# A change to a kernel

A Trainium2 kernel in raw Bass. Each change is traced through the code before it is run; then its result is given, and at the end why.

## The inputs

From the reference program:

~~~python
kernel_name = 'mk_conv_seq_d2_conv_nhwc256_4ca787'
~~~

The reference program's inputs, by name, type and shape:

~~~text
x: float32 [4, 64, 256, 256]
L0_conv_z: float32 [1, 256, 33]
L0_conv_Xw1: float32 [33, 64]
L0_conv_Xb1: float32 [64]
L0_conv_Xw2: float32 [64, 64]
L0_conv_Xb2: float32 [64]
L0_conv_Xw3: float32 [64, 64]
L0_conv_Xb3: float32 [64]
L0_conv_Xwo: float32 [64, 64]
L0_conv_Xfreq: float32 [1, 64]
L0_conv_Yw1: float32 [33, 64]
L0_conv_Yb1: float32 [64]
L0_conv_Yw2: float32 [64, 64]
L0_conv_Yb2: float32 [64]
L0_conv_Yw3: float32 [64, 64]
L0_conv_Yb3: float32 [64]
L0_conv_Ywo: float32 [64, 64]
L0_conv_Yfreq: float32 [1, 64]
L0_conv_bias: float32 [64]
L1_conv_weights: float32 [64, 256, 256]
L1_conv_gamma: float32 [64]
L1_conv_beta: float32 [64]
~~~

## The kernel

This version passes the check below. Parts that the changes do not touch are left out, as marked.

~~~python
import math
from contextlib import ExitStack
import concourse.bass as bass
import numpy as np
from concourse import mybir
F32 = mybir.dt.float32
F32R = mybir.dt.float32r
ALU = mybir.AluOpType
ACT = mybir.ActivationFunctionType
P = 128
BLOCKS = 2
SIDE = P * BLOCKS
EMB = 33
ORDER = 64
PAD = P + SIDE
BN_EPS = 1e-5
COL_ZT, COL_W1 = 0, SIDE
COL_BIAS, COL_FREQ = COL_W1 + P, COL_W1 + P + 3
COL_W2, COL_W3, COL_WO = (COL_FREQ + 1 + i * P for i in range(3))
COL_DECAY = COL_WO + P
COL_CHAN = COL_DECAY + SIDE
ROUND_MAGIC = 1.5 * 2.0 ** 23
TWO_PI_BELOW = float(np.nextafter(np.float32(2.0 * math.pi), np.float32(0.0)))
WARM_FIRST, WARM_LAYER, WARM_TOEPLITZ = 3, 3, 28
UNROLL = 8
LOAD_AHEAD = 4
LAG_T = 1
LAG_W, LAG_U, LAG_Z, LAG_RED = 2, 2, 3, 4
LAG_MEAN = 6
LAG_SPREAD, LAG_TOTAL, LAG_POWER, LAG_NORM = 7, 8, 9, 10
LAG_LOAD_XT, LAG_LOAD_T, LAG_LOAD_W, LAG_LOAD_X = 1, 3, 3, 5
LAG_STORE = LOAD_AHEAD + LAG_NORM + 1
END_STEPS = 1
class Step:
    def __init__(self, body, place):
        self.body, self.place = body, place
    def static(self):
        return isinstance(self.body, int)
    def number(self, offset=0):
        return self.body * UNROLL + (self.place + offset)
    def channel(self, offset=0):
        return self.body * (UNROLL // 2) + (self.place // 2 + offset)
    def trail(self, lag):
        return Step(self.body, self.place - lag)
    def first_of_channel(self):
        return self.place % 2 == 0
    def half(self):
        return self.place % 2
    def slot(self, n):
        return self.place % n
    def ring(self, n):
        return self.place // 2 % n
    def turn(self, n):
        return self.body * (UNROLL // (2 * n)) + (self.place // 2 // n + 1)
def run_steps(engine, pairs, fill, last_lag, stage):
    for s in range(fill):
        stage(Step(s // UNROLL, s % UNROLL))
    with engine.Fori(fill // UNROLL, pairs // UNROLL) as body:
        for place in range(UNROLL):
            stage(Step(body, place))
    for s in range(pairs, pairs + last_lag + 1):
        stage(Step(s // UNROLL, s % UNROLL))
def build(nc, x, xt, wt, params, out):
    CH, IMGS = xt.shape[0], xt.shape[2]
    PAIR = IMGS // 2
    PAIRS = CH * 2
    assert IMGS == 4 and PAIRS % UNROLL == 0
    GROUPS = IMGS * BLOCKS
    XR = 4
    NPARAM = params.shape[1]
    def active(st):
        return not st.static() or 0 <= st.number() < PAIRS
    def starts(st):
        return st.first_of_channel() and active(st)
    def ending(st, count):
        return st.static() and PAIRS - count <= st.number() < PAIRS
    def last_pair(st):
        return st.static() and st.number() == PAIRS - 1
    def second_pair(st):
        return st.static() and st.number() == 1
    def wait(eng, sem, st, offset):
        if not st.static() or st.number(offset) > 0:
            eng.wait_ge(sem, st.number(offset))
    def wait_chan(eng, sem, st, offset):
        if not st.static() or st.channel(offset) > 0:
            eng.wait_ge(sem, st.channel(offset))
    with ExitStack() as ctx:
        def sb(name, shape, dt=F32):
            return ctx.enter_context(nc.sbuf_tensor(name, shape, dt))
        def ps(name, shape):
            return ctx.enter_context(nc.psum_tensor(name, shape, F32))
        def sem(name):
            return ctx.enter_context(nc.semaphore(name))
        pad_dram = nc.dram_tensor("filters_padded", [2, CH, PAD], F32, kind="Internal")
        own_dram = nc.dram_tensor("partition_moments", [XR, 2 * P], F32, kind="Internal")
        par = sb("par", [P, NPARAM])
        freq_turns = sb("freq_turns", [P, 1])
        ones = sb("ones", [P, P], F32R)
# ... lines 99 to 102 left out
        xl = sb("xl", [P, 4, PAIR, SIDE], F32R)
        toep_whole = sb("toep_whole", [P, XR, 2, SIDE])
        toep = sb("toep", [P, 2, 2, 2, SIDE], F32R)
        uh = sb("uh", [P, 2, BLOCKS, PAIR, SIDE], F32R)
        ul = sb("ul", [P, 2, BLOCKS, PAIR, SIDE], F32R)
        z_sb = sb("z_sb", [P, XR, 2, BLOCKS, PAIR, SIDE])
        out_sb = sb("out_sb", [P, 2, BLOCKS, PAIR, SIDE])
        zh = sb("zh", [P, 2, BLOCKS, PAIR, SIDE], F32R)
        zl = sb("zl", [P, 2, BLOCKS, PAIR, SIDE], F32R)
        w_sb = sb("w_sb", [P, 2, BLOCKS, SIDE])
        wh = sb("wh", [P, 2, BLOCKS, SIDE], F32R)
        wl = sb("wl", [P, 2, BLOCKS, SIDE], F32R)
        products = sb("products", [P, 2, BLOCKS, PAIR, SIDE], mybir.dt.bfloat16)
        red = sb("red", [P, XR, GROUPS])
        stat = sb("stat", [P, XR, GROUPS, 6])
        own = sb("own", [P, XR, 2])
# ... lines 119 to 121 left out
        var_sum = sb("var_sum", [P, 2, 1])
        last_moment = sb("last_moment", [P, 2, 1])
        neg_mean = sb("neg_mean", [P, XR, 1])
        dev = sb("dev", [P, XR, 1])
        spacer = sb("spacer", [P, 1])
        veps = sb("veps", [P, XR, 1])
        rstd = sb("rstd", [P, XR, 1])
        gain = sb("gain", [P, XR, 1])
        offset = sb("offset", [P, XR, 1])
        shift = sb("shift", [P, XR, GROUPS])
        early = [z_sb[:, i].rearrange("p c k b w -> p (c k b w)") for i in range(XR)]
        filt = early[2][:, 0:PAD]
        arg, turns, part, hid = (early[3][:, i * SIDE:(i + 1) * SIDE] for i in range(4))
        HALVES = [slice(P * i, P * (i + 1)) for i in range(2)]
        ps_u = ps("ps_u", [P, BLOCKS, PAIR, SIDE])
        ps_z = ps("ps_z", [P, BLOCKS, PAIR, SIDE])
        ps_c = ps("ps_c", [P, BLOCKS, PAIR, SIDE])
        ps_avg = ps("ps_avg", [P, 2, 3])
        first_landed = sem("first_landed")
        weights_landed = sem("weights_landed")
        rest_landed = sem("rest_landed")
        const_ready = sem("const_ready")
        layer_done = sem("layer_done")
        reduced = sem("reduced")
# ... lines 146 to 166 left out
        bn_ready = sem("bn_ready")
        red_ready = sem("red_ready")
        shifted = sem("shifted")
        mean_in = sem("mean_in")
        averaged = sem("averaged")
        neg_mean_ready = sem("neg_mean_ready")
# ... lines 173 to 175 left out
        var_sum_ready = sem("var_sum_ready")
        totals_ready = sem("totals_ready")
        veps_ready = sem("veps_ready")
        rstd_ready = sem("rstd_ready")
        dev_ready = sem("dev_ready")
        moment_in = sem("moment_in")
        gain_ready = sem("gain_ready")
        offset_ready = sem("offset_ready")
        shift_ready = sem("shift_ready")
        norm_done = sem("norm_done")
        last_done = sem("last_done")
        last_done_act = sem("last_done_act")
        last_shift = sem("last_shift")
        stored = [sem(f"stored{h}") for h in range(2)]
        def chan_value(kind, st):
            return par[:, bass.ds(st.channel(COL_CHAN + kind * CH), 1)]
        def z_parts(zs):
            if last_pair(zs):
                return uh[:, 0], ul[:, 0]
            return zh[:, zs.slot(2)], zl[:, zs.slot(2)]
        def u_bank(us):
            return ps_c if second_pair(us) else ps_u
        block = ctx.enter_context(nc.Block())
        @block.sync
        def _(sp):
            for start, end, landed in ((0, COL_W2, first_landed), (COL_W2, COL_DECAY, weights_landed),
                                       (COL_DECAY, NPARAM, rest_landed)):
                sp.dma_start(par[:, start:end], params[:, start:end]).then_inc(landed, 16)
            def load_xt(m, slot):
                sp.dma_start(xt_sb[:, slot, :, :, :].rearrange("p b k h -> p (b k h)"),
                             xt[m, :, :, :, :].rearrange("p b k h -> p (b k h)"))\
                    .then_inc(xt_landed[slot], 16)
# ... lines 208 to 211 left out
            def load_w(m, slot):
                sp.dma_start(w_sb[:, slot, :, :].rearrange("p k w -> p (k w)"),
                             wt[m, :, :, :].rearrange("p k w -> p (k w)"))\
                    .then_inc(w_landed[slot], 16)
            def load_toeplitz(m, slot):
                src = bass.AP(pad_dram, m * PAD + 1, [[1, P], [CH * PAD, 2], [1, SIDE]])
                sp.dma_start(toep_whole[:, slot, :, :], src).then_inc(t_landed[slot], 16)
            load_xt(0, 0)
            load_w(0, 0)
            load_xt(1, 1)
            sp.wait_ge(filt_ready, 1)
            sp.dma_start(pad_dram[:, :, :].rearrange("f c n -> (f c) n"), filt[:, :])\
                .then_inc(filt_stored, 16)
            sp.wait_ge(filt_stored, 16)
            def stage(st):
                done = st.trail(LAG_STORE)
                if active(done):
                    m, h = done.channel(), done.half()
                    normed = z_sb[:, done.ring(XR), h] if ending(done, 4) else out_sb[:, h]
                    if ending(done, 2):
                        for k in range(BLOCKS):
                            sp.wait_ge(last_done, BLOCKS * h + k + 1)
                            if h == 1:
                                sp.wait_ge(last_done_act, k + 1)
                            sp.dma_start(out[m, :, h, k, :, :].rearrange("p b w -> p (b w)"),
                                         normed[:, k].rearrange("p b w -> p (b w)"))\
                                .then_inc(stored[h], 16)
                    else:
                        wait(sp, norm_done, done, 1)
                        sp.dma_start(out[m, :, h, :, :, :].rearrange("p k b w -> p (k b w)"),
                                     normed.rearrange("p k b w -> p (k b w)"))\
                            .then_inc(stored[h], 16)
                ts = st.trail(LAG_LOAD_T)
                if starts(ts):
                    wait(sp, u_done, ts, -2 * XR + 2)
                    load_toeplitz(ts.channel(), ts.ring(XR))
                ws = st.trail(LAG_LOAD_W)
                if starts(ws) and not (ws.static() and ws.channel() < 1):
                    wait_chan(sp, wl_ready, ws, -1)
                    load_w(ws.channel(), ws.ring(2))
                xs = st.trail(LAG_LOAD_X)
                if active(xs):
                    wait(sp, z_ready, xs, -3)
                    load_x(xs.channel(), xs.half(), xs.slot(4))
                ts = st.trail(LAG_LOAD_XT)
                if starts(ts) and not (ts.static() and ts.channel() < 2):
                    wait(sp, u_done, ts, -2 * XR + 2)
                    load_xt(ts.channel(), ts.ring(XR))
            run_steps(sp, PAIRS, 2 * UNROLL, LAG_STORE, stage)
            for h in range(2):
                sp.wait_ge(stored[h], 16 * (CH - 1 + BLOCKS))
        @block.gpsimd
        def _(pool):
            nc.gpsimd.memset(filt[:, 0:P], 0.0).then_inc(const_ready, 1)
            nc.gpsimd.memset(ones[:, :].bitcast(F32), 1.0 / P).then_inc(const_ready, 1)
            nc.gpsimd.memset(minus_half[:, :], -0.5).then_inc(const_ready, 1)
            nc.gpsimd.memset(everyone[:, :, 2 * P:2 * P + 2], P * BN_EPS).then_inc(const_ready, 1)
            pool.wait_ge(const_ready, 4)
            def shift_means(ms):
                r = ms.ring(XR)
                wait(pool, red_ready, ms, 2)
                wait(pool, bn_ready, ms, 2)
                means = stat[:, r].rearrange("p g (h s) -> p g h s", h=2)[:, :, :, 1]
                nc.gpsimd.tensor_tensor(means, means, red[:, r].unsqueeze(2).broadcast_to([P, GROUPS, 2]),
                                        ALU.add).then_inc(shifted, 1)
            def inverse_deviation(vs):
                r = vs.ring(XR)
                wait_chan(pool, veps_ready, vs, 1)
                nc.gpsimd.tensor_tensor(rstd[:, r], veps[:, r], minus_half[:, :], ALU.pow).then_inc(rstd_ready, 1)
            def stage(st):
                ms = st.trail(LAG_MEAN)
                if starts(ms) and not ending(ms, 4):
                    shift_means(ms)
                ts = st.trail(LAG_T)
                if starts(ts):
                    t = ts.ring(2)
                    wait_chan(pool, th_ready, ts, 1)
                    nc.gpsimd.tensor_tensor(toep[:, t, :, 1], toep_whole[:, ts.ring(XR)],
                                            toep[:, t, :, 0].bitcast(F32), ALU.subtract)\
                        .then_inc(tl_ready, 1)
                if active(st):
                    wait(pool, xh_ready, st, 1)
                    r, h = st.ring(XR), st.half()
                    nc.gpsimd.tensor_tensor(xl[:, st.slot(4)], xt_sb[:, r, PAIR * h:PAIR * (h + 1), 0],
                                            xh[:, st.slot(4)].bitcast(F32), ALU.subtract)\
                        .then_inc(xl_ready, 1)
                ws = st.trail(LAG_W)
                if starts(ws):
                    r = ws.ring(2)
                    wait_chan(pool, wh_ready, ws, 1)
                    nc.gpsimd.tensor_tensor(wl[:, r], w_sb[:, r], wh[:, r].bitcast(F32),
                                            ALU.subtract).then_inc(wl_ready, 1)
                vs = st.trail(LAG_POWER)
                if starts(vs) and not ending(vs, 6):
                    inverse_deviation(vs)
                zs = st.trail(LAG_Z)
                if active(zs):
                    wait(pool, zh_ready, zs, 1)
                    r, h = zs.ring(XR), zs.half()
                    high, low = z_parts(zs)
                    nc.gpsimd.tensor_tensor(low, z_sb[:, r, h], high.bitcast(F32), ALU.subtract)\
                        .then_inc(zl_ready, 1)
            run_steps(pool, PAIRS, 2 * UNROLL, LAG_MEAN - 3, stage)
            inverse_deviation(Step(0, PAIRS - 6))
            shift_means(Step(0, PAIRS - 4))
            inverse_deviation(Step(0, PAIRS - 4))
            shift_means(Step(0, PAIRS - 2))
            inverse_deviation(Step(0, PAIRS - 2))
        @block.scalar
        def _(act):
            for layer in range(3):
                for i, half in enumerate(HALVES):
                    act.wait_ge(reduced, 6 * layer + 6 + i)
                    nc.scalar.activation(hid[:, half], part[:, half], ACT.Sin, scale=TWO_PI_BELOW)\
                        .then_inc(hid_ready, 1)
            def stage(st):
                if active(st):
                    r, h = st.ring(XR), st.half()
                    if h == 0:
                        act.wait_ge(xt_landed[r], st.turn(XR) * 16)
                    wait(act, u_done, st, -3)
                    nc.scalar.activation(xh[:, st.slot(4)], xt_sb[:, r, PAIR * h:PAIR * (h + 1), 0],
                                         ACT.Copy).then_inc(xh_ready, 1)
# ... lines 335 to 342 left out
                if starts(ws):
                    r = ws.ring(2)
                    act.wait_ge(w_landed[r], ws.turn(2) * 16)
                    wait(act, c_done, ws, -2)
                    nc.scalar.activation(wh[:, r], w_sb[:, r], ACT.Copy).then_inc(wh_ready, 1)
                us = st.trail(LAG_U)
                if active(us):
                    wait(act, u_done, us, 1)
                    wait(act, y_done, us, -1)
                    nc.scalar.activation(uh[:, us.slot(2)], u_bank(us)[:, :, :, :], ACT.Copy)\
                        .then_inc(uh_ready, 1)
                no = st.trail(LAG_NORM)
                if starts(no) and not ending(no, 2):
                    r = no.ring(XR)
                    wait_chan(act, offset_ready, no, 1)
                    nc.scalar.activation(shift[:, r], red[:, r], ACT.Identity, bias=offset[:, r],
                                         scale=gain[:, r]).then_inc(shift_ready, 1)
                if active(no) and not ending(no, 2):
                    if no.first_of_channel():
                        wait_chan(act, shift_ready, no, 1)
                    r, h = no.ring(XR), no.half()
                    to = out_sb[:, h]
                    if ending(no, 4):
                        to = z_sb[:, r, h]
                    elif not no.static() or no.channel() > 0:
                        act.wait_ge(stored[h], no.channel() * 16)
                    for k in range(BLOCKS):
                        for b in range(PAIR):
                            g = (h * BLOCKS + k) * PAIR + b
                            last = nc.scalar.activation(to[:, k, b], z_sb[:, r, h, k, b], ACT.Identity,
                                                        bias=shift[:, r, g:g + 1], scale=gain[:, r])
                    last.then_inc(norm_done, 1)
                ms = st.trail(LAG_MEAN)
                if starts(ms) and not ending(ms, 4):
                    r = ms.ring(XR)
                    wait_chan(act, mean_in, ms, 1)
                    nc.scalar.dma_start(own_dram[r:r + 1, :].rearrange("o (p n) -> (o p) n", n=2), own[:, r])\
                        .then_inc(gathered, 16)
                ss = st.trail(LAG_SPREAD)
                if starts(ss) and not ending(ss, 4):
                    act.wait_ge(gathered, ss.channel(1) * 16)
                    nc.scalar.dma_start(everyone[:, ss.ring(2), 0:2 * P],
                                        bass.AP(own_dram, ss.ring(XR) * 2 * P, [[0, P], [1, 2 * P]]))\
                        .then_inc(spread[ss.ring(2)], 16)
                zs = st.trail(LAG_Z)
                if active(zs):
                    wait(act, z_ready, zs, 1)
                    if last_pair(zs):
                        wait(act, y_done, zs, 0)
                    else:
                        wait(act, c_done, zs, -1)
                    r, h = zs.ring(XR), zs.half()
                    nc.scalar.activation(z_parts(zs)[0], z_sb[:, r, h], ACT.Copy).then_inc(zh_ready, 1)
            run_steps(act, PAIRS, 2 * UNROLL, LAG_NORM, stage)
            act.wait_ge(last_shift, 1)
            r = (CH - 1) % XR
            for k in range(BLOCKS):
                rows = z_sb[:, r, 1, k, PAIR - 1]
                g = (BLOCKS + k) * PAIR + PAIR - 1
                nc.scalar.activation(rows, rows, ACT.Identity, bias=shift[:, r, g:g + 1],
                                     scale=gain[:, r]).then_inc(last_done_act, 1)
        @block.tensor
        def _(pe):
            def mm(o, a, b, start, stop):
                return nc.tensor.matmul(o, a, b, start=start, stop=stop)
            def keep_warm(count):
                for _ in range(count):
                    mm(ps_c[:, 0], ones[:, :], ones[:, :].unsqueeze(1).broadcast_to([P, SIDE * PAIR // P, P]), True, True)
            pe.wait_ge(const_ready, 4)
            keep_warm(WARM_FIRST)
            pe.wait_ge(first_landed, 16)
            for i, half in enumerate(HALVES):
                mm(ps_u[:, i, 0, 0:P], par[0:EMB, COL_W1:COL_W1 + P],
                   par[0:EMB, COL_ZT + half.start:COL_ZT + half.stop], True, True).then_inc(layer_done, 1)
            pe.wait_ge(weights_landed, 16)
            for layer, col in enumerate((COL_W2, COL_W3, COL_WO)):
                keep_warm(WARM_LAYER)
# ... lines 420 to 425 left out
            def product_y(zs):
                wait(pe, ul_ready, zs, 1)
                wait(pe, z_ready, zs, 0)
                s, t = zs.slot(2), zs.ring(2)
                for a in range(BLOCKS):
                    for h in range(a + 1):
                        cols = slice(P * (a - h), P * (a - h + 1))
                        t_h, t_l = toep[:, t, 0, 0, cols], toep[:, t, 0, 1, cols]
                        mm(ps_z[:, a], t_h, uh[:, s, h], h == 0, False)
                        mm(ps_z[:, a], t_h, ul[:, s, h], False, False)
                        last = mm(ps_z[:, a], t_l, uh[:, s, h], False, h == a)
                last.then_inc(y_done, 1)
            def product_c(cs, bank, blocks=range(BLOCKS)):
                wait_chan(pe, wl_ready, cs, 1)
                wait(pe, zl_ready, cs, 1)
                w = cs.ring(2)
                high, low = z_parts(cs)
                for a in blocks:
                    for k in range(BLOCKS):
                        w_h, w_l = wh[:, w, k, P * a:P * (a + 1)], wl[:, w, k, P * a:P * (a + 1)]
                        mm(bank[:, a], w_h, high[:, k], k == 0, False)
                        mm(bank[:, a], w_h, low[:, k], False, False)
                        last = mm(bank[:, a], w_l, high[:, k], False, k == BLOCKS - 1)
                if BLOCKS - 1 in blocks:
                    last.then_inc(c_done, 1)
            def stage(st):
                us = st.trail(LAG_U)
                if active(us):
                    r, t = us.ring(XR), us.ring(2)
                    if us.first_of_channel():
                        wait_chan(pe, tl_ready, us, 1)
                    wait(pe, xl_ready, us, 1)
                    if not second_pair(us):
                        wait(pe, ul_ready, us, 0)
                    s = us.slot(4)
                    for h in range(BLOCKS):
                        rows = slice(P * h, P * (h + 1))
                        for b in range(PAIR):
                            o = u_bank(us)[:, h, b, :]
                            mm(o, xh[:, s, b, rows], toep[:, t, 1, 0, :], True, False)
                            mm(o, xh[:, s, b, rows], toep[:, t, 1, 1, :], False, False)
                            mm(o, xl[:, s, b, rows], toep[:, t, 1, 0, :], False, False)
                            last = mm(o[:, P:SIDE], xt_sb[:, r, PAIR * us.half() + b, 1, rows],
                                      toep_whole[:, r, 1, 0:P], False, True)
                    last.then_inc(u_done, 1)
                zs = st.trail(LAG_Z)
                if active(zs):
                    product_y(zs)
                cs = st.trail(LAG_RED)
                if st.static() and st.number() >= PAIRS:
                    late = Step(0, PAIRS - 4)
                    wait(pe, red_ready, late, 0)
                    product_c(late, ps_c, [st.number() - PAIRS])
                elif active(cs):
                    wait(pe, red_ready, cs, 0)
                    product_c(cs, ps_c)
            run_steps(pe, PAIRS, UNROLL, END_STEPS, stage)
            end = [Step(0, i) for i in range(PAIRS - 3, PAIRS)]
            def average_first(m):
                pe.wait_ge(mean_in, m + 1)
                mm(ps_avg[:, m % 2, 0:2], ones[:, :].bitcast(F32), own[:, m % XR], True, True).then_inc(averaged, 1)
            def average_moment(m):
                pe.wait_ge(moment_in, m - (CH - 2) + 1)
                mm(ps_avg[:, m % 2, 2:3], ones[:, :].bitcast(F32), last_moment[:, m % 2], True, True)\
                    .then_inc(averaged, 1)
            product_y(end[2])
            product_c(end[0], ps_u)
            pe.wait_ge(red_ready, PAIRS - 3)
            product_c(end[1], ps_c)
            pe.wait_ge(red_ready, PAIRS - 2)
            product_c(end[2], ps_u, [0])
            average_first(CH - 2)
            product_c(end[2], ps_u, [1])
            average_moment(CH - 2)
            average_first(CH - 1)
            average_moment(CH - 1)
        @block.vector
        def _(dve):
            dve.wait_ge(first_landed, 16)
            nc.vector.tensor_scalar(freq_turns[:, :], par[:, COL_FREQ:COL_FREQ + 1], 1.0 / (2.0 * math.pi),
                                    None, ALU.mult).then_inc(reduced, 1)
            for layer in range(3):
                for i, half in enumerate(HALVES):
                    dve.wait_ge(layer_done, 2 * layer + 1 + i)
                    dve.wait_ge(reduced, 6 * layer + 1 + i)
                    nc.vector.tensor_scalar(arg[:, half], ps_u[:, i, 0, 0:P],
                                            par[:, COL_BIAS + layer:COL_BIAS + layer + 1],
                                            freq_turns[:, 0:1], ALU.add, ALU.mult).then_inc(reduced, 1)
                for i, half in enumerate(HALVES):
                    dve.wait_ge(reduced, 6 * layer + 2 + i)
# ... lines 516 to 529 left out
            def totals(vs):
                e, r = vs.ring(2), vs.ring(XR)
                dve.wait_ge(spread[e], vs.turn(2) * 16)
                everyones = everyone[:, e].rearrange("p (n two) -> p two n", two=2)
                nc.vector.bn_stats(mean_stat[:, e], everyones[:, 0, 0:P]).then_inc(mean_stat_ready, 1)
                nc.vector.tensor_reduce(var_sum[:, e], everyones[:, 1, :], mybir.AxisListType.X, ALU.add)\
                    .then_inc(var_sum_ready, 1)
                wait_chan(dve, mean_stat_ready, vs, 1)
                nc.vector.memset(spacer[:, :], 0.0)
                nc.vector.bn_aggr(mean_var[:, e], mean_stat[:, e]).then_inc(totals_ready, 1)
                wait_chan(dve, totals_ready, vs, 1)
                wait_chan(dve, var_sum_ready, vs, 1)
                nc.vector.tensor_scalar(veps[:, r], var_sum[:, e], 1.0 / P, mean_var[:, e, 1:2],
                                        ALU.mult, ALU.add).then_inc(veps_ready, 1)
                nc.vector.tensor_scalar(neg_mean[:, r], mean_var[:, e, 0:1], -1.0, None, ALU.mult)\
                    .then_inc(neg_mean_ready, 1)
            def gain_and_offset(vs):
                r = vs.ring(XR)
                wait_chan(dve, neg_mean_ready, vs, 1)
                wait_chan(dve, rstd_ready, vs, 1)
                nc.vector.tensor_scalar(gain[:, r], rstd[:, r], chan_value(1, vs), None, ALU.mult)\
                    .then_inc(gain_ready, 1)
                wait_chan(dve, gain_ready, vs, 1)
                nc.vector.tensor_scalar(offset[:, r], neg_mean[:, r], gain[:, r], chan_value(2, vs),
                                        ALU.mult, ALU.add).then_inc(offset_ready, 1)
            def mean_of_partition(ms):
                r = ms.ring(XR)
                wait_chan(dve, shifted, ms, 1)
                nc.vector.memset(spacer[:, :], 0.0)
                nc.vector.bn_aggr(own[:, r], stat[:, r].rearrange("p g s -> p (g s)"))\
                    .then_inc(mean_in, 1)
            def whole_z(zs):
                r, h = zs.ring(XR), zs.half()
                dve.wait_ge(x_landed[zs.slot(4)], zs.turn(2) * 16)
                wait(dve, norm_done, zs, 1 - 2 * XR)
                wait(dve, y_done, zs, 1)
                nc.vector.scalar_tensor_tensor(
                    out=z_sb[:, r, h].rearrange("p k b w -> p (k b w)"),
                    in0=x_sb[:, zs.slot(4)].rearrange("p k b w -> p (k b w)"),
                    scalar=chan_value(0, zs), in1=ps_z[:, :, :, :].rearrange("p k b w -> p (k b w)"),
                    op0=ALU.mult, op1=ALU.add).then_inc(z_ready, 1)
            def reduce_rows(cs, bank):
                r, h = cs.ring(XR), cs.half()
                wait(dve, c_done, cs, 1)
                for k in range(BLOCKS):
                    for b in range(PAIR):
                        g = (h * BLOCKS + k) * PAIR + b
                        last = nc.vector.tensor_tensor_reduce(
                            products[:, cs.slot(2), k, b], z_sb[:, r, h, k, b], bank[:, k, b],
                            1.0 / math.sqrt(SIDE), 0.0, ALU.mult, ALU.add, red[:, r, g:g + 1])
                last.then_inc(red_ready, 1)
            def statistics(zs):
                wait(dve, z_ready, zs, 1)
                r, h = zs.ring(XR), zs.half()
                for k in range(BLOCKS):
                    for b in range(PAIR):
                        last = nc.vector.bn_stats(stat[:, r, (h * BLOCKS + k) * PAIR + b],
                                                  z_sb[:, r, h, k, b])
                last.then_inc(bn_ready, 1)
            def stage(st):
                gs = st.trail(LAG_NORM)
                if starts(gs):
                    gain_and_offset(gs)
                ms = st.trail(LAG_MEAN)
                if starts(ms):
                    mean_of_partition(ms)
                us = st.trail(LAG_U)
                if active(us):
                    wait(dve, uh_ready, us, 1)
                    nc.vector.tensor_tensor(ul[:, us.slot(2)], u_bank(us)[:, :, :, :],
                                            uh[:, us.slot(2)].bitcast(F32), ALU.subtract)\
                        .then_inc(ul_ready, 1)
                zs = st.trail(LAG_Z)
                if active(zs):
                    whole_z(zs)
                cs = st.trail(LAG_RED)
                if st.static() and st.number() >= PAIRS:
                    if st.number() == PAIRS + 1:
                        gain_and_offset(Step(0, PAIRS - 8))
                        reduce_rows(Step(0, PAIRS - 4), ps_c)
                elif active(cs):
                    reduce_rows(cs, ps_c)
                if active(zs) and not ending(zs, 2):
                    statistics(zs)
                vs = st.trail(LAG_TOTAL)
                if starts(vs):
                    totals(vs)
            run_steps(dve, PAIRS, 2 * UNROLL, END_STEPS, stage)
            end = [Step(0, i) for i in range(PAIRS - 3, PAIRS)]
            before, final = Step(0, PAIRS - 4), Step(0, PAIRS - 2)
            def first_averages(vs):
                r, e = vs.ring(XR), vs.ring(2)
                dve.wait_ge(averaged, 2 * e + 1)
                nc.vector.tensor_scalar(neg_mean[:, r], ps_avg[:, e, 0:1], -1.0, None, ALU.mult)\
                    .then_inc(neg_mean_ready, 1)
                nc.vector.tensor_scalar(var_sum[:, e], ps_avg[:, e, 1:2], BN_EPS, None, ALU.add)\
                    .then_inc(var_sum_ready, 1)
                dve.wait_ge(neg_mean_ready, vs.channel(1))
                nc.vector.tensor_scalar(dev[:, r], own[:, r, 0:1], neg_mean[:, r], None, ALU.add)\
                    .then_inc(dev_ready, 1)
                dve.wait_ge(dev_ready, e + 1)
                nc.vector.tensor_scalar(last_moment[:, e], dev[:, r], dev[:, r], None, ALU.mult)\
                    .then_inc(moment_in, 1)
            def second_average(vs):
                r, e = vs.ring(XR), vs.ring(2)
                dve.wait_ge(averaged, 2 * e + 2)
                dve.wait_ge(var_sum_ready, vs.channel(1))
                nc.vector.tensor_scalar(veps[:, r], ps_avg[:, e, 2:3], var_sum[:, e], None, ALU.add)\
                    .then_inc(veps_ready, 1)
            whole_z(end[2])
            statistics(end[1])
            totals(Step(0, PAIRS - 6))
            reduce_rows(end[0], ps_u)
            gain_and_offset(Step(0, PAIRS - 6))
            mean_of_partition(before)
            reduce_rows(end[1], ps_c)
            first_averages(before)
            statistics(end[2])
            second_average(before)
            reduce_rows(end[2], ps_u)
            gain_and_offset(before)
            mean_of_partition(final)
            first_averages(final)
            second_average(final)
            gain_and_offset(final)
            r = final.ring(XR)
            dve.wait_ge(offset_ready, CH)
            nc.vector.tensor_scalar(shift[:, r], red[:, r], gain[:, r], offset[:, r], ALU.mult, ALU.add)\
                .then_inc(last_shift, 1)
            dve.wait_ge(last_shift, 1)
            for h in range(2):
                for k in range(BLOCKS):
                    for b in range(PAIR - h):
                        g = (h * BLOCKS + k) * PAIR + b
                        rows = z_sb[:, r, h, k, b]
                        last = nc.vector.tensor_scalar(rows, rows, gain[:, r], shift[:, r, g:g + 1],
                                                       ALU.mult, ALU.add)
                    last.then_inc(last_done, 1)
def decay_rows(channels):
    t = np.linspace(0.0, 1.0, SIDE).astype(np.float32)
    deltas = np.linspace(math.log(0.01) / 1.5, math.log(0.01) / 0.3, channels).astype(np.float32)
    decay = np.exp((-t[None, :] * np.abs(deltas)[:, None]).astype(np.float32))
    return np.concatenate([decay, decay / np.float32(2 * SIDE)]).astype(np.float32)
def kernel(**inputs):
# ... lines 674 to 685 left out
    params = np.zeros((P, COL_CHAN + 3 * ch), np.float32)
# ... lines 687 to 690 left out
        params[0:ORDER, col:col + ORDER] = a["L0_conv_X" + name]
        params[ORDER:P, col + ORDER:col + P] = a["L0_conv_Y" + name]
    for i, name in enumerate(("b1", "b2", "b3", "freq")):
        params[0:ORDER, COL_BIAS + i] = a["L0_conv_X" + name].reshape(-1)
        params[ORDER:P, COL_BIAS + i] = a["L0_conv_Y" + name].reshape(-1)
    params[:, COL_DECAY:COL_DECAY + SIDE] = decay_rows(ch)
    for i, name in enumerate(("L0_conv_bias", "L1_conv_gamma", "L1_conv_beta")):
        params[:, COL_CHAN + i * ch:COL_CHAN + (i + 1) * ch] = a[name][None, :]
    arrays = {"x_in": x_in, "xt_in": xt_in, "wt_in": wt_in, "params_in": params}
    nc = bacc.Bacc("TRN2", target_bir_lowering=False, num_devices=1)
    args = [nc.dram_tensor(n, v.shape, mybir.dt.from_np(v.dtype), kind="ExternalInput").ap()
            for n, v in arrays.items()]
    out = nc.dram_tensor("out", x_in.shape, F32, kind="ExternalOutput").ap()
# ... lines 704 to 708 left out
~~~

## The check

Each version is built for the chip and then run in the instruction-level simulator with its race detector on. The run must end, and the outputs must be finite and agree with the reference within bounds. A version can fail by a data race, a semaphore race, a deadlock, NaN or inf, wrong values, a read of memory that it has not written, or a refusal by the build. The simulator fills memory that was never written with NaN and refuses most reads of bytes that still belong to an earlier tile.

## Change 1, to the kernel above

~~~diff
--- before.py
+++ after.py
@@ -18,7 +18,8 @@
 COL_BIAS, COL_FREQ = COL_W1 + P, COL_W1 + P + 3
 COL_W2, COL_W3, COL_WO = (COL_FREQ + 1 + i * P for i in range(3))
 COL_DECAY = COL_WO + P
-COL_CHAN = COL_DECAY + SIDE
+COL_CENTER = COL_DECAY + SIDE
+COL_CHAN = COL_CENTER + P
 ROUND_MAGIC = 1.5 * 2.0 ** 23
 TWO_PI_BELOW = float(np.nextafter(np.float32(2.0 * math.pi), np.float32(0.0)))
 WARM_FIRST, WARM_LAYER, WARM_TOEPLITZ = 3, 3, 28
@@ -50,6 +51,8 @@
         return self.place % n
     def ring(self, n):
         return self.place // 2 % n
+    def turns_gone(self, n):
+        return self.body * (UNROLL // (2 * n)) + self.place // 2 // n
     def turn(self, n):
         return self.body * (UNROLL // (2 * n)) + (self.place // 2 // n + 1)
 def run_steps(engine, pairs, fill, last_lag, stage):
@@ -106,7 +109,7 @@
         uh = sb("uh", [P, 2, BLOCKS, PAIR, SIDE], F32R)
         ul = sb("ul", [P, 2, BLOCKS, PAIR, SIDE], F32R)
         z_sb = sb("z_sb", [P, XR, 2, BLOCKS, PAIR, SIDE])
-        out_sb = sb("out_sb", [P, 2, BLOCKS, PAIR, SIDE])
+        out_sb = sb("out_sb", [P, 4, BLOCKS, PAIR, SIDE])
         zh = sb("zh", [P, 2, BLOCKS, PAIR, SIDE], F32R)
         zl = sb("zl", [P, 2, BLOCKS, PAIR, SIDE], F32R)
         w_sb = sb("w_sb", [P, 2, BLOCKS, SIDE])
@@ -136,7 +139,7 @@
         ps_u = ps("ps_u", [P, BLOCKS, PAIR, SIDE])
         ps_z = ps("ps_z", [P, BLOCKS, PAIR, SIDE])
         ps_c = ps("ps_c", [P, BLOCKS, PAIR, SIDE])
-        ps_avg = ps("ps_avg", [P, 2, 3])
+        ps_avg = ps("ps_avg", [P, 2, 4])
         first_landed = sem("first_landed")
         weights_landed = sem("weights_landed")
         rest_landed = sem("rest_landed")
@@ -186,7 +189,18 @@
         last_done = sem("last_done")
         last_done_act = sem("last_done_act")
         last_shift = sem("last_shift")
-        stored = [sem(f"stored{h}") for h in range(2)]
+        stored = [sem(f"stored{i}") for i in range(4)]
+        last_stored = sem("last_stored")
+        last_stored_act = sem("last_stored_act")
+        last_centred = sem("last_centred")
+        late_gain = sem("late_gain")
+        late_scaled = sem("late_scaled")
+        late_offset = sem("late_offset")
+        late_rows = sem("late_rows")
+        last_means = sem("last_means")
+        last_red = sem("last_red")
+        def chan_column(kind, m):
+            return par[:, COL_CHAN + kind * CH + m:COL_CHAN + kind * CH + m + 1]
         def chan_value(kind, st):
             return par[:, bass.ds(st.channel(COL_CHAN + kind * CH), 1)]
         def z_parts(zs):
@@ -227,20 +241,23 @@
                 done = st.trail(LAG_STORE)
                 if active(done):
                     m, h = done.channel(), done.half()
-                    normed = z_sb[:, done.ring(XR), h] if ending(done, 4) else out_sb[:, h]
+                    normed = z_sb[:, done.ring(XR), h] if ending(done, 4) else out_sb[:, done.slot(4)]
                     if ending(done, 2):
-                        for k in range(BLOCKS):
-                            sp.wait_ge(last_done, BLOCKS * h + k + 1)
-                            if h == 1:
-                                sp.wait_ge(last_done_act, k + 1)
+                        for k in range(h, BLOCKS):
+                            if h == 0:
+                                sp.wait_ge(last_done, k + 1)
+                            else:
+                                sp.wait_ge(last_done_act, 1)
                             sp.dma_start(out[m, :, h, k, :, :].rearrange("p b w -> p (b w)"),
                                          normed[:, k].rearrange("p b w -> p (b w)"))\
-                                .then_inc(stored[h], 16)
+                                .then_inc(last_stored, 16)
                     else:
                         wait(sp, norm_done, done, 1)
+                        if ending(done, 3):
+                            sp.wait_ge(late_rows, 1)
                         sp.dma_start(out[m, :, h, :, :, :].rearrange("p k b w -> p (k b w)"),
                                      normed.rearrange("p k b w -> p (k b w)"))\
-                            .then_inc(stored[h], 16)
+                            .then_inc(stored[done.slot(4)], 16)
                 ts = st.trail(LAG_LOAD_T)
                 if starts(ts):
                     wait(sp, u_done, ts, -2 * XR + 2)
@@ -258,8 +275,9 @@
                     wait(sp, u_done, ts, -2 * XR + 2)
                     load_xt(ts.channel(), ts.ring(XR))
             run_steps(sp, PAIRS, 2 * UNROLL, LAG_STORE, stage)
-            for h in range(2):
-                sp.wait_ge(stored[h], 16 * (CH - 1 + BLOCKS))
+            for i in range(4):
+                sp.wait_ge(stored[i], 16 * (CH // 2 - i // 2))
+            sp.wait_ge(last_stored, 16 * 3)
         @block.gpsimd
         def _(pool):
             nc.gpsimd.memset(filt[:, 0:P], 0.0).then_inc(const_ready, 1)
@@ -278,6 +296,17 @@
                 r = vs.ring(XR)
                 wait_chan(pool, veps_ready, vs, 1)
                 nc.gpsimd.tensor_tensor(rstd[:, r], veps[:, r], minus_half[:, :], ALU.pow).then_inc(rstd_ready, 1)
+            def late_gain_and_offset(vs):
+                r, m = vs.ring(XR), vs.channel()
+                turn = m - (CH - 3) + 1
+                pool.wait_ge(rstd_ready, m + 1)
+                nc.gpsimd.tensor_tensor(gain[:, r], rstd[:, r], chan_column(1, m), ALU.mult).then_inc(late_gain, 1)
+                pool.wait_ge(late_gain, turn)
+                pool.wait_ge(neg_mean_ready, m + 1)
+                nc.gpsimd.tensor_tensor(offset[:, r], neg_mean[:, r], gain[:, r], ALU.mult).then_inc(late_scaled, 1)
+                pool.wait_ge(late_scaled, turn)
+                nc.gpsimd.tensor_tensor(offset[:, r], offset[:, r], chan_column(2, m), ALU.add)\
+                    .then_inc(late_offset, 1)
             def stage(st):
                 ms = st.trail(LAG_MEAN)
                 if starts(ms) and not ending(ms, 4):
@@ -305,6 +334,9 @@
                 if starts(vs) and not ending(vs, 6):
                     inverse_deviation(vs)
                 zs = st.trail(LAG_Z)
+                if last_pair(zs):
+                    inverse_deviation(Step(0, PAIRS - 6))
+                    late_gain_and_offset(Step(0, PAIRS - 6))
                 if active(zs):
                     wait(pool, zh_ready, zs, 1)
                     r, h = zs.ring(XR), zs.half()
@@ -312,10 +344,9 @@
                     nc.gpsimd.tensor_tensor(low, z_sb[:, r, h], high.bitcast(F32), ALU.subtract)\
                         .then_inc(zl_ready, 1)
             run_steps(pool, PAIRS, 2 * UNROLL, LAG_MEAN - 3, stage)
-            inverse_deviation(Step(0, PAIRS - 6))
             shift_means(Step(0, PAIRS - 4))
             inverse_deviation(Step(0, PAIRS - 4))
-            shift_means(Step(0, PAIRS - 2))
+            late_gain_and_offset(Step(0, PAIRS - 4))
             inverse_deviation(Step(0, PAIRS - 2))
         @block.scalar
         def _(act):
@@ -354,19 +385,22 @@
                 no = st.trail(LAG_NORM)
                 if starts(no) and not ending(no, 2):
                     r = no.ring(XR)
-                    wait_chan(act, offset_ready, no, 1)
+                    if ending(no, 6):
+                        act.wait_ge(late_offset, no.channel() - (CH - 3) + 1)
+                    else:
+                        wait_chan(act, offset_ready, no, 1)
                     nc.scalar.activation(shift[:, r], red[:, r], ACT.Identity, bias=offset[:, r],
                                          scale=gain[:, r]).then_inc(shift_ready, 1)
                 if active(no) and not ending(no, 2):
                     if no.first_of_channel():
                         wait_chan(act, shift_ready, no, 1)
                     r, h = no.ring(XR), no.half()
-                    to = out_sb[:, h]
+                    to = out_sb[:, no.slot(4)]
                     if ending(no, 4):
                         to = z_sb[:, r, h]
-                    elif not no.static() or no.channel() > 0:
-                        act.wait_ge(stored[h], no.channel() * 16)
-                    for k in range(BLOCKS):
+                    elif not no.static() or no.channel() > 1:
+                        act.wait_ge(stored[no.slot(4)], no.turns_gone(2) * 16)
+                    for k in range(BLOCKS - (1 if ending(no, 3) else 0)):
                         for b in range(PAIR):
                             g = (h * BLOCKS + k) * PAIR + b
                             last = nc.scalar.activation(to[:, k, b], z_sb[:, r, h, k, b], ACT.Identity,
@@ -396,11 +430,18 @@
             run_steps(act, PAIRS, 2 * UNROLL, LAG_NORM, stage)
             act.wait_ge(last_shift, 1)
             r = (CH - 1) % XR
-            for k in range(BLOCKS):
-                rows = z_sb[:, r, 1, k, PAIR - 1]
-                g = (BLOCKS + k) * PAIR + PAIR - 1
-                nc.scalar.activation(rows, rows, ACT.Identity, bias=shift[:, r, g:g + 1],
-                                     scale=gain[:, r]).then_inc(last_done_act, 1)
+            def norm_last(k, b):
+                rows = z_sb[:, r, 1, k, b]
+                g = (BLOCKS + k) * PAIR + b
+                return nc.scalar.activation(rows, rows, ACT.Identity, bias=shift[:, r, g:g + 1], scale=gain[:, r])
+            norm_last(1, 0)
+            norm_last(1, 1).then_inc(last_done_act, 1)
+            norm_last(0, 1).then_inc(last_done_act, 1)
+            act.wait_ge(last_done_act, 2)
+            act.wait_ge(last_done, BLOCKS + 1)
+            nc.scalar.dma_start(out[CH - 1, :, 1, 0, :, :].rearrange("p b w -> p (b w)"),
+                                z_sb[:, r, 1, 0].rearrange("p b w -> p (b w)")).then_inc(last_stored_act, 16)
+            act.wait_ge(last_stored_act, 16)
         @block.tensor
         def _(pe):
             def mm(o, a, b, start, stop):
@@ -484,6 +525,12 @@
             def average_first(m):
                 pe.wait_ge(mean_in, m + 1)
                 mm(ps_avg[:, m % 2, 0:2], ones[:, :].bitcast(F32), own[:, m % XR], True, True).then_inc(averaged, 1)
+            def average_last():
+                pe.wait_ge(mean_in, CH)
+                pe.wait_ge(rest_landed, 16)
+                mm(ps_avg[:, 1, 3:4], par[:, COL_CENTER:COL_CENTER + P], own[:, (CH - 1) % XR, 0:1], True, True)\
+                    .then_inc(averaged, 1)
+                mm(ps_avg[:, 1, 0:2], ones[:, :].bitcast(F32), own[:, (CH - 1) % XR], True, True).then_inc(averaged, 1)
             def average_moment(m):
                 pe.wait_ge(moment_in, m - (CH - 2) + 1)
                 mm(ps_avg[:, m % 2, 2:3], ones[:, :].bitcast(F32), last_moment[:, m % 2], True, True)\
@@ -497,7 +544,7 @@
             average_first(CH - 2)
             product_c(end[2], ps_u, [1])
             average_moment(CH - 2)
-            average_first(CH - 1)
+            average_last()
             average_moment(CH - 1)
         @block.vector
         def _(dve):
@@ -568,7 +615,7 @@
                     in0=x_sb[:, zs.slot(4)].rearrange("p k b w -> p (k b w)"),
                     scalar=chan_value(0, zs), in1=ps_z[:, :, :, :].rearrange("p k b w -> p (k b w)"),
                     op0=ALU.mult, op1=ALU.add).then_inc(z_ready, 1)
-            def reduce_rows(cs, bank):
+            def reduce_rows(cs, bank, done=red_ready):
                 r, h = cs.ring(XR), cs.half()
                 wait(dve, c_done, cs, 1)
                 for k in range(BLOCKS):
@@ -577,7 +624,7 @@
                         last = nc.vector.tensor_tensor_reduce(
                             products[:, cs.slot(2), k, b], z_sb[:, r, h, k, b], bank[:, k, b],
                             1.0 / math.sqrt(SIDE), 0.0, ALU.mult, ALU.add, red[:, r, g:g + 1])
-                last.then_inc(red_ready, 1)
+                last.then_inc(done, 1)
             def statistics(zs):
                 wait(dve, z_ready, zs, 1)
                 r, h = zs.ring(XR), zs.half()
@@ -617,53 +664,72 @@
             run_steps(dve, PAIRS, 2 * UNROLL, END_STEPS, stage)
             end = [Step(0, i) for i in range(PAIRS - 3, PAIRS)]
             before, final = Step(0, PAIRS - 4), Step(0, PAIRS - 2)
-            def first_averages(vs):
+            def deviation_of_means(vs):
                 r, e = vs.ring(XR), vs.ring(2)
-                dve.wait_ge(averaged, 2 * e + 1)
+                dve.wait_ge(averaged, 1)
+                nc.vector.tensor_tensor(dev[:, r], own[:, r, 0:1], ps_avg[:, e, 0:1], ALU.subtract)\
+                    .then_inc(dev_ready, 1)
+                dve.wait_ge(dev_ready, 1)
+                nc.vector.tensor_scalar(last_moment[:, e], dev[:, r], dev[:, r], None, ALU.mult)\
+                    .then_inc(moment_in, 1)
+            def mean_and_variance(vs):
+                r, e = vs.ring(XR), vs.ring(2)
                 nc.vector.tensor_scalar(neg_mean[:, r], ps_avg[:, e, 0:1], -1.0, None, ALU.mult)\
                     .then_inc(neg_mean_ready, 1)
                 nc.vector.tensor_scalar(var_sum[:, e], ps_avg[:, e, 1:2], BN_EPS, None, ALU.add)\
                     .then_inc(var_sum_ready, 1)
-                dve.wait_ge(neg_mean_ready, vs.channel(1))
-                nc.vector.tensor_scalar(dev[:, r], own[:, r, 0:1], neg_mean[:, r], None, ALU.add)\
-                    .then_inc(dev_ready, 1)
-                dve.wait_ge(dev_ready, e + 1)
-                nc.vector.tensor_scalar(last_moment[:, e], dev[:, r], dev[:, r], None, ALU.mult)\
-                    .then_inc(moment_in, 1)
-            def second_average(vs):
+            def whole_variance(vs, count):
                 r, e = vs.ring(XR), vs.ring(2)
-                dve.wait_ge(averaged, 2 * e + 2)
+                dve.wait_ge(averaged, count)
                 dve.wait_ge(var_sum_ready, vs.channel(1))
                 nc.vector.tensor_scalar(veps[:, r], ps_avg[:, e, 2:3], var_sum[:, e], None, ALU.add)\
                     .then_inc(veps_ready, 1)
+            def norm_rows(vs, h, k, b):
+                r, g = vs.ring(XR), (h * BLOCKS + k) * PAIR + b
+                rows = z_sb[:, r, h, k, b]
+                return nc.vector.tensor_scalar(rows, rows, gain[:, r], shift[:, r, g:g + 1], ALU.mult, ALU.add)
+            totals(Step(0, PAIRS - 6))
             whole_z(end[2])
             statistics(end[1])
-            totals(Step(0, PAIRS - 6))
             reduce_rows(end[0], ps_u)
-            gain_and_offset(Step(0, PAIRS - 6))
+            statistics(end[2])
             mean_of_partition(before)
             reduce_rows(end[1], ps_c)
-            first_averages(before)
-            statistics(end[2])
-            second_average(before)
-            reduce_rows(end[2], ps_u)
-            gain_and_offset(before)
-            mean_of_partition(final)
-            first_averages(final)
-            second_average(final)
-            gain_and_offset(final)
+            deviation_of_means(before)
+            mean_and_variance(before)
+            reduce_rows(end[2], ps_u, last_red)
+            whole_variance(before, 2)
             r = final.ring(XR)
-            dve.wait_ge(offset_ready, CH)
-            nc.vector.tensor_scalar(shift[:, r], red[:, r], gain[:, r], offset[:, r], ALU.mult, ALU.add)\
+            dve.wait_ge(last_red, 1)
+            dve.wait_ge(red_ready, PAIRS - 1)
+            dve.wait_ge(bn_ready, PAIRS)
+            means = stat[:, r].rearrange("p g (h s) -> p g h s", h=2)[:, :, :, 1]
+            nc.vector.tensor_tensor(means, means, red[:, r].unsqueeze(2).broadcast_to([P, GROUPS, 2]), ALU.add).then_inc(last_means, 1)
+            dve.wait_ge(last_means, 1)
+            nc.vector.memset(spacer[:, :], 0.0)
+            nc.vector.bn_aggr(own[:, r], stat[:, r].rearrange("p g s -> p (g s)")).then_inc(mean_in, 1)
+            dve.wait_ge(averaged, 3)
+            nc.vector.tensor_scalar(last_moment[:, 1], ps_avg[:, 1, 3:4], ps_avg[:, 1, 3:4], None, ALU.mult)\
+                .then_inc(moment_in, 1)
+            dve.wait_ge(averaged, 4)
+            mean_and_variance(final)
+            dve.wait_ge(shift_ready, CH - 1)
+            norm_rows(before, 1, 1, 0)
+            whole_variance(final, 5)
+            dve.wait_ge(neg_mean_ready, CH)
+            nc.vector.tensor_scalar(red[:, r], red[:, r], neg_mean[:, r], None, ALU.add).then_inc(last_centred, 1)
+            norm_rows(before, 1, 1, 1).then_inc(late_rows, 1)
+            dve.wait_ge(rstd_ready, CH)
+            nc.vector.tensor_scalar(gain[:, r], rstd[:, r], chan_column(1, CH - 1), None, ALU.mult)\
+                .then_inc(gain_ready, 1)
+            dve.wait_ge(last_centred, 1)
+            dve.wait_ge(gain_ready, CH - 2)
+            nc.vector.tensor_scalar(shift[:, r], red[:, r], gain[:, r], chan_column(2, CH - 1), ALU.mult, ALU.add)\
                 .then_inc(last_shift, 1)
             dve.wait_ge(last_shift, 1)
-            for h in range(2):
-                for k in range(BLOCKS):
-                    for b in range(PAIR - h):
-                        g = (h * BLOCKS + k) * PAIR + b
-                        rows = z_sb[:, r, h, k, b]
-                        last = nc.vector.tensor_scalar(rows, rows, gain[:, r], shift[:, r, g:g + 1],
-                                                       ALU.mult, ALU.add)
+            for h, k, b in ((0, 0, 0), (0, 0, 1), (0, 1, 0), (0, 1, 1), (1, 0, 0)):
+                last = norm_rows(final, h, k, b)
+                if b == 1 or h == 1:
                     last.then_inc(last_done, 1)
 def decay_rows(channels):
     t = np.linspace(0.0, 1.0, SIDE).astype(np.float32)
@@ -694,6 +760,7 @@
         params[0:ORDER, COL_BIAS + i] = a["L0_conv_X" + name].reshape(-1)
         params[ORDER:P, COL_BIAS + i] = a["L0_conv_Y" + name].reshape(-1)
     params[:, COL_DECAY:COL_DECAY + SIDE] = decay_rows(ch)
+    params[:, COL_CENTER:COL_CENTER + P] = np.eye(P) - 1.0 / P
     for i, name in enumerate(("L0_conv_bias", "L1_conv_gamma", "L1_conv_beta")):
         params[:, COL_CHAN + i * ch:COL_CHAN + (i + 1) * ch] = a[name][None, :]
     arrays = {"x_in": x_in, "xt_in": xt_in, "wt_in": wt_in, "params_in": params}
~~~

### Trace

1. The diff, hunk by hunk.
 - `COL_CENTER` adds 128 columns to `par`; `COL_CHAN` moves up.
 - `turns_gone` is added. `out_sb` goes from 2 to 4 slots.
 - `ps_avg` becomes `[P, 2, 4]`. `stored` becomes four semaphores, and several single-use semaphores are added.
 - SP: stores count per slot, with `last_stored` and `late_rows`.
 - Pool: `late_gain_and_offset` for channels CH-3 and CH-2; the last `shift_means` leaves Pool.
 - ACT: slot waits, half of pair PAIRS-3, three final rows, and one DMA.
 - PE: `average_last` writes column 3, then columns 0:2, of `ps_avg[:, 1]`.
 - DVE: the tail is reordered and `first_averages` is split.
 - Host: the centring matrix fills the new columns.

2. Store slots. Pair n uses slot n % 4. The norm waits for `stored[no.slot(4)]` at `turns_gone(2) * 16`. With UNROLL 8 that is `body * 2 + place // 4`, which is n // 4. Pair 4 waits 16, the store of pair 0; pair 8 waits 32. A trailing negative place floors consistently. At the end, pairs 0..PAIRS-3 give slots 0 and 1 CH/2 stores each, and slots 2 and 3 CH/2 - 1. This equals `CH // 2 - i // 2`. `last_stored` receives h=0 k=0, h=0 k=1 and h=1 k=1, which is 48. Counts close.

3. Can the slot wait hang? Act norms pair n+4 at step n+14 and needs SP step n+15. Before that, SP waits at step n+14 for `z_ready` n+6, made by DVE around step n+8. `norm_done` n+1 comes from act step n+10. Neither needs act step n+14, so there is no cycle.

4. Gain counts. The DVE stages run to s = PAIRS+1. `gain_and_offset` covers channels 0..CH-5, and the explicit call covers CH-4, giving CH-3 increments of `gain_ready`. The final gain makes CH-2, matching `dve.wait_ge(gain_ready, CH - 2)`. Pool does CH-3 (turn 1) and CH-2 (turn 2). Act waits `late_offset` at 1 and 2. These close.

5. Does Pool block in `last_pair(zs)`, at step PAIRS+2? It needs `veps_ready` CH-2 from `totals(Step(0, PAIRS - 6))`, now ahead of `whole_z(end[2])`. That needs the spread DMA issued at act step PAIRS+1, which depends on `gathered` and on `mean_in` CH-2 from DVE step PAIRS. None of these needs the last `zl_ready`. No cycle.

6. Does Pool overwrite a `gain` or `offset` slot still being read? CH-2 takes ring 2, last used by CH-6, pairs PAIRS-12 and PAIRS-11. DVE at step PAIRS waited in `whole_z` for `norm_done` PAIRS-10, which covers both, and Pool follows through `veps_ready`. For the final channel, `whole_z(end[2])` waits `norm_done` PAIRS-8, past CH-5's pairs. Closed.

7. Tail counts. `red_ready` reaches PAIRS-1 and `last_red` reaches 1; `bn_ready` reaches PAIRS. `mean_in` reaches CH-1 with `before` and CH with the final `bn_aggr`. `averaged` goes 1 (first), 2 (moment), 3 (centre), 4 (first of the last), 5 (moment). DVE waits 1, 2, 3, 4, 5 in that order. `moment_in` reaches 2. Same-engine reads of `dev`, `neg_mean`, `var_sum`, `last_means`, `gain` and `shift` each have a wait.

8. Pair PAIRS-3. Act norms only k=0. DVE norms `(before, 1, 1, 0)` and `(1, 1, 1)` after `shift_ready` CH-1. SP waits both `norm_done` and `late_rows`. Final rows: DVE writes five, ACT writes (1,1,0), (1,1,1) and (1,0,1). `last_done` reaches 3. The ACT DMA waits `last_done_act` 2 and `last_done` 3. Complete, with no row written twice.

9. Operands. `last_moment[:, 1]` is made with a PSUM tensor and a PSUM pointer scalar; pointer scalars do not count towards the limit of one PSUM tensor input. `deviation_of_means` has one SBUF and one PSUM tensor. Pool touches SBUF only. `par[:, COL_CENTER...]` is symmetric, so the transposed operand does no harm, and PE waits `rest_landed`. `own - mean` equals the old deviation. The last `shift` is (red - mean) * gain + beta, the same value as before. SBUF grows by 8 KiB plus 512 bytes, a small growth.

10. Now the `ps_avg` bank. It holds 32 bytes per partition, so every column shares one bank. The old `first_averages` read column 0 and column 1 before the op that increments `moment_in`, so PE's `average_moment` could write only after them. Is that still so? The new order is `deviation_of_means(before)`, ending in `.then_inc(moment_in, 1)`, followed by `mean_and_variance(before)`, which reads `ps_avg[:, 0, 0:1]` and `[:, 0, 1:2]`. PE waits only for `moment_in` 1 and then writes `ps_avg[:, 0, 2:3]`. `product_c(end[2], ps_u, [1])` sits before it in PE order, but it has no wait on those reads. The bytes differ, the bank is the same, and nothing orders the two.

11. The second place is `average_last`. Matmul one writes column 3 and increments `averaged` to 3; matmul two follows with no wait and writes `ps_avg[:, 1, 0:2]`. DVE runs `dve.wait_ge(averaged, 3)` and reads `ps_avg[:, 1, 3:4]`. The wait for 4 comes only after that read. The read and the second matmul both follow the first matmul with nothing to order the two, so overlap is likely rather than remote. The PSUM page of the Trainium skill says a TensorE write and a VectorE read in one bank and quadrant collide even at disjoint columns, and says to guard by bank.

12. Are the values harmed otherwise? The start flag of matmul two clears the written-bits of the bank, not its data. Column 3 has no later accumulation. Byte by byte, every read follows its writer: column 3 after 3, columns 0:2 after 4, column 2 after 5. A detector that compares only bytes would find nothing here.

13. Is the rest of the printed PSUM use clean by bank? One block of `ps_u`, `ps_z` or `ps_c` is 512 fp32, exactly a bank. The printed start-up matmuls place the halves in different blocks, and the new tail keeps `reduce_rows` behind `c_done`. The two `ps_avg` places are the only unordered pairs found in one bank.

14. Weighing. Counts, values and progress close throughout. The faults are bank conflicts: first `mean_and_variance(before)` against `average_moment(CH - 2)`, which is possible, then the centre read against the second matmul of `average_last`, which is nearly sure to overlap. Whether the check works by bank or by byte decides the outcome. The forecast is a PSUM bank conflict reported as a data race, with a pass as the close alternative.

Verdict before the run: it fails with a data race (chance of passing: 45 in 100).

### Result

The version failed with a data race.

~~~text
PsumBankConflict: PSUM bank conflict (core 0): PE WRITE(ps_avg) and the earlier DVE READ(ps_avg) both use PSUM bank 6, partitions 0-31, and nothing orders them: the earlier instruction is DVE instruction #2428 and engine PE is only synchronized with DVE instructions through #2426.
Prior Instruction I-2780 : DVE TensorScalarPtr out=[dt.float32@var_sum_set:[[2, 128], [1, 1]]] in=[dt.float32@ps_avg_set+1:[[8, 128], [1, 1]], 0.00001] op0=AluOpType.add reverse0=False op1=AluOpType.bypass reverse1=False apply_transpose=False is_tensor_scalar_addr=False is_scalar_tensor_tensor=False is_tensor_tensor_scan=False negate_second_output=False  update:S[var_sum_ready]++1
Current Instruction I-2018 :  PE Matmult wait:S[moment_in]>=1 out=[dt.float32@ps_avg_set+2:[[8, 128], [1, 1]]] in=[dt.float32@last_moment_set:[[2, 128], [1, 1]], dt.float32@ones_set:[[128, 128], [1, 128]]] start_tensor_calc=True stop_tensor_calc=True tile_size=(128, 128) tile_position=(0, 0)  update:S[averaged]++1
~~~

## Trying a fix

Step 10 found this: the `ps_avg` write that waits for `moment_in` 1 is I-2018; the unordered read, DVE #2428, is I-2780, which updates `var_sum_ready`; PE is synchronized only through #2426. `average_moment` must wait for `var_sum_ready` too. Step 11's pair needs mending as well.

~~~diff
--- before.py
+++ after.py
@@ -534,4 +534,5 @@
             def average_moment(m):
                 pe.wait_ge(moment_in, m - (CH - 2) + 1)
+                pe.wait_ge(var_sum_ready, m + 1)
                 mm(ps_avg[:, m % 2, 2:3], ones[:, :].bitcast(F32), last_moment[:, m % 2], True, True)\
                     .then_inc(averaged, 1)
@@ -709,8 +710,7 @@
             nc.vector.memset(spacer[:, :], 0.0)
             nc.vector.bn_aggr(own[:, r], stat[:, r].rearrange("p g s -> p (g s)")).then_inc(mean_in, 1)
-            dve.wait_ge(averaged, 3)
+            dve.wait_ge(averaged, 4)
             nc.vector.tensor_scalar(last_moment[:, 1], ps_avg[:, 1, 3:4], ps_avg[:, 1, 3:4], None, ALU.mult)\
                 .then_inc(moment_in, 1)
-            dve.wait_ge(averaged, 4)
             mean_and_variance(final)
             dve.wait_ge(shift_ready, CH - 1)
~~~

`totals` makes CH-2 increments of `var_sum_ready`, `before` CH-1 and `final` CH, so `m + 1` fits both moments and covers the reads of columns 0 and 1. Waiting for `averaged` 4 puts the column 3 read after both matmuls. The DVE reaches each of those increments without needing the moment matmul that waits for it, so no cycle arises. The remaining risk is a fault elsewhere in the reordered tail that the first report hid. Chance of passing: 86 in 100.

The patched version passed the check.

The run confirms that the added wait for `var_sum_ready` and the raised wait for `averaged` satisfy the bank check, and that the kernel ends without a deadlock; the patched version was not run on a chip. The patch cures the fault with order that this bank layout needs. It gives up two overlaps: the moment matmul with the reads of the averages, and the centre column's square with the second matmul of `average_last`. No run tested the hunks alone. No further place shows in the printed lines.

## Why change 1 failed

The rule comes from the message and from the PSUM page of the Trainium skill: a TensorE write and a VectorE read in one bank and quadrant at once collide even at disjoint columns. In the passing kernel `first_averages` made both reads before raising `moment_in`, so that wait covered them. The page reports an error status and mostly wrong reads, so a chip would be harmed whenever the two overlap (not run).

The trace in hindsight. The forecast was right. Step 10 decided it. The result settles the doubt left open in steps 12 and 14: between a TensorE write and a VectorE read in PSUM the detector works by bank and partitions, not by bytes.

Step 11's pair is not named by the message. The code shows it unordered as well; its "overlap is likely" is a timing estimate, not run. The patched version makes the column 3 read wait for both matmuls of `average_last`.

Step 13 is false where it calls the two `ps_avg` places the only unordered pairs, and step 14 leaves out the same third place. The last channel's `last_moment` raises `moment_in` to 2 before `mean_and_variance(final)` reads `ps_avg[:, 1, 0:1]` and `[:, 1, 1:2]`, while `average_moment(CH - 1)` waits for that count and writes `ps_avg[:, 1, 2:3]` in the same bank. The patched version orders that pair too, since `m + 1` is CH there.

To carry over. When a reordering moves a PSUM read behind the increment that releases a TensorE write, or a matmul is added behind one whose result is being read, compare the two by bank and quadrant rather than by column.
